# A change to a kernel

A Trainium2 kernel in raw Bass. Each change is traced through the code before it is run; then its result is given, and at the end why.

## The inputs

The reference program's inputs, by name, type and shape:

~~~text
x: float32 [128, 768]
src: int32 [2176]
dst: int32 [2176]
edge_attr_256: float32 [2176, 256]
L0_gnn_Wn: float32 [768, 768]
L0_gnn_bn: float32 [768]
L0_gnn_We: float32 [768, 256]
L0_gnn_be: float32 [768]
L0_gnn_W1: float32 [3, 768, 1536]
L0_gnn_b1: float32 [3, 768]
L0_gnn_ln_g: float32 [3, 768]
L0_gnn_ln_b: float32 [3, 768]
L0_gnn_W2: float32 [3, 768, 768]
L0_gnn_b2: float32 [3, 768]
L0_gnn_Wqkv: float32 [2304, 768]
L0_gnn_bqkv: float32 [2304]
L0_gnn_Wo: float32 [768, 768]
L0_gnn_bo: float32 [768]
L1_gnn_W: float32 [64, 64]
L1_gnn_attn_l: float32 [1, 12, 64]
L1_gnn_attn_r: float32 [1, 12, 64]
L1_gnn_W_res: float32 [64, 64]
L2_gnn_W1: float32 [768, 768]
L2_gnn_att_src1: float32 [768]
L2_gnn_att_dst1: float32 [768]
L2_gnn_b1: float32 [768]
L2_gnn_W2: float32 [768, 768]
L2_gnn_att_src2: float32 [768]
L2_gnn_att_dst2: float32 [768]
L2_gnn_b2: float32 [768]
L3_gnn_W1: float32 [768, 1024]
L3_gnn_a_src1: float32 [4, 256]
L3_gnn_a_dst1: float32 [4, 256]
L3_gnn_b1: float32 [1024]
L3_gnn_g1: float32 [1024]
L3_gnn_be1: float32 [1024]
L3_gnn_Wr1: float32 [768, 1024]
L3_gnn_br1: float32 [1024]
L3_gnn_W2: float32 [1024, 768]
L3_gnn_a_src2: float32 [1, 768]
L3_gnn_a_dst2: float32 [1, 768]
L3_gnn_b2: float32 [768]
L3_gnn_g2: float32 [768]
L3_gnn_be2: float32 [768]
L3_gnn_Wr2: float32 [1024, 768]
L3_gnn_br2: float32 [768]
~~~

## The kernel

This version passes the check below. Parts that the changes do not touch are left out, as marked.

~~~python
import concourse.bass as bass
from concourse import mybir
from contextlib import ExitStack
F32 = mybir.dt.float32
BF16 = mybir.dt.bfloat16
F32R = mybir.dt.float32r
I32 = mybir.dt.int32
ALU = mybir.AluOpType
ACT = mybir.ActivationFunctionType
AX = mybir.AxisListType
P = 128
D = 768
DE = 256
E = 2176
EC = E // P
KC = D // P
HALF = D // 2
HC = 3
LAYERS = 3
H0, DH = 8, 96
H1, O1 = 12, 64
H3, O3 = 4, 256
D3 = H3 * O3
K3 = D3 // P
SLOPE = 0.2
EPS = 1e-5
MASKED = -1e30
UNIT = 1536
REGION = 9
RING = 2 * REGION
U_WN, U_WE, U_LAYER, U_Q, U_K, U_V, U_WO, U_C1, U_C2 = 0, 3, 9, 36, 39, 42, 45, 48, 51
U_G1, U_R1, U_G2, U_R2, U_END = 54, 58, 62, 66, 70
PRELUDE = 4
EDGE_CUTS = [0, 6, 12, EC]
EDGE_PARTS = len(EDGE_CUTS) - 1
# ... lines 36 to 72 left out
ROW_LEN = [sum(n for _, n in g) for g in ROWS]
ROW_COLS = [n // P for n in ROW_LEN]
# ... lines 75 to 80 left out
COL_BE, COL_C1B, COL_G1G, COL_G1B, COL_LNG = 0, KC, 2 * KC, 2 * KC + K3, 2 * KC + 2 * K3
COL_LNB = COL_LNG + LAYERS * KC
COL_R1B = COL_LNB + LAYERS * KC
COLS = COL_R1B + K3
# ... lines 85 to 91 stand in the diff
def gnn_kernel(nc, x_in, src_in, dst_in, edge_in, stream_in, cols_in, rows_in, blk_in, blka_in, att_in, out):
    ctx = ExitStack()
    with ctx:
        def sb(name, shape, dt=F32):
            return ctx.enter_context(nc.sbuf_tensor(name, shape, dt))
        sems = {}
        def sem(name):
            if name not in sems:
                sems[name] = ctx.enter_context(nc.semaphore(name))
            return sems[name]
        def sb_under(name, shape, parts):
            with nc.sbuf_tensor(name, shape, F32) as whole:
                pass
            return whole, [sb(*p) for p in parts]
# ... lines 106 to 114 left out
        cols = sb("cols", [P, COLS])
        warm = sb("warm", [P, 512], BF16)
        ident = sb("ident", [P, P])
        identb = sb("identb", [P, P], BF16)
        onesf = sb("onesf", [P, P])
# ... lines 120 to 126 stand in the diff
        mask1 = sb("mask1", [P, 4, P], BF16)
        mask2 = sb("mask2", [P, 4, P], BF16)
        deg = sb("deg", [P, 1])
        degB = sb("degB", [P, P])
# ... lines 131 to 144 stand in the diff
        mhalf = sb("mhalf", [P, 1])
        rstd = sb("rstd", [P, 1])
        small = sb("small", [P, 64])
        bd = sb("bd", [P, 2 * P])
        blk = sb("blk", [P, 2 * O1])
        blka = sb("blka", [O1, 2 * O1 + 2 * H1])
        wlr = sb("wlr", [P, 2 * H1])
        RG = 2 * H1 * P + 4 * D + 4 * H0 * P - D
        with nc.sbuf_tensor("edge_parts", [P, EC * (2 * P + DE)], F32R) as edge_parts:
            pass
        region, (_, act_parts) = sb_under("region", [P, RG], [
            ("region_head", [P, RG - 6 * D], F32), ("act_parts", [P, 6 * D], F32R)])
        deep_high, deep_low = (act_parts[:, i * D3:(i + 1) * D3].rearrange("p (k n) -> p k n", k=K3) for i in (1, 2))
# ... lines 158 to 163 stand in the diff
        src_edge = edge_parts[:, EC * P:EC * (2 * P + DE)].rearrange("p (k n) -> p k n", k=EC)
        E0 = (REGION - 3) * UNIT
        features = ring[:, E0:E0 + EC * DE].rearrange("p (k n) -> p k n", k=EC)
        features_low = lows_r[:, E0:E0 + EC * DE].rearrange("p (k n) -> p k n", k=EC)
        assert EC * DE <= 3 * UNIT
# ... lines 169 to 179 left out
        e12 = part(A0, H1 * P).rearrange("p (h n) -> p h n", h=H1)
# ... lines 181 to 191 left out
        bank = [ctx.enter_context(nc.psum_tensor(f"bank{i}", [P, 512], F32)) for i in range(8)]
        A, T, G = bank[0:4], bank[4:6], bank[6:8]
        NB = [G[0], G[1], A[0], A[1]]
        hidden_banks = [A[0:2] if l % 2 == 0 else G for l in range(LAYERS)]
        spare_banks = [G if l % 2 == 0 else A[0:2] for l in range(LAYERS)]
# ... lines 197 to 201 left out
        def _(sp):
# ... lines 203 to 206 left out
            def load_edges(i):
                k = slice(EDGE_CUTS[i], EDGE_CUTS[i + 1])
                sp.dma_start(features[:, k, :], edge_in[:, k, :]).then_inc(sem(f"edges{i}_in"), 16)
            def load_vectors(name):
                at, n = ATT_AT[name]
                sp.dma_start(att[name], att_in[:, at:at + n].partition_broadcast(P)).then_inc(sem(name + "_att_in"), 16)
            sp.dma_start(x[:, :], x_in).then_inc(sem("x_in"), 16)
            load(0, place(0), 0)
            sp.dma_start(edge_idx[:, EC:2 * EC], dst_in).then_inc(sem("dst_in"), 16)
            sp.dma_start(edge_idx[:, 0:EC], src_in).then_inc(sem("src_in"), 16)
            sp.dma_start(rows_f, rows_in).then_inc(sem("rows_in"), 16)
# ... lines 218 to 220 left out
            sp.dma_start(blka[:, :], blka_in).then_inc(sem("blka_in"), 16)
            sp.dma_start(cols[:, :], cols_in).then_inc(sem("cols_in"), 16)
# ... lines 223 to 225 left out
            at = col = 0
            for g in range(2):
                sp.dma_start(scratch[:, at:at + ROW_LEN[g]].rearrange("j (p c) -> p j c", c=ROW_COLS[g]),
                             parts[:, :, col:col + ROW_COLS[g]]).then_inc(sem("row_scratch"), 16)
                at += ROW_LEN[g]
                col += ROW_COLS[g]
            for j in range(REGION):
                if j < PRELUDE:
                    sp.wait_ge(sem(f"weights{j}_in"), 16)
# ... lines 235 to 242 stand in the diff
                                     scratch[:, g * ROW_LEN[0]:g * ROW_LEN[0] + ROW_LEN[g]]
                                     ).then_inc(sem("rows_ready"), 16)
            sp.dma_start(blk[:, :], blk_in).then_inc(sem("blk_in"), 16)
            load_vectors("c1")
            def layer_read(l, j):
                sp.wait_ge(sem("hidden_read" if j < 6 else "update_read"),
# ... lines 249 to 254 left out
            def follow(u):
                j = u % REGION
                sp.wait_ge(sem(f"weights{j}_in"), 16 * (u // REGION - (0 if j < PRELUDE else 1)))
# ... lines 258 to 263 left out
            for u in range(U_C1, U_C2):
                sp.wait_ge(sem(f"weights{u % REGION}_in"), 16 * (U_Q // REGION + (1 if u % REGION < PRELUDE else 0)))
# ... lines 266 to 301 left out
        def _(pool):
# ... lines 303 to 305 left out
            pool.memset(onesf[:, :], 1.0).then_inc(sem("constants"), 1)
            pool.memset(ones3[:, :], 1.0).then_inc(sem("constants"), 1)
# ... lines 308 to 321 left out
            def subtract_high(l, j):
                u = slice(j * UNIT, (j + 1) * UNIT)
                pool.wait_ge(sem("weight_high"), REGION * l + (j + 1))
# ... lines 325 to 341 left out
        def _(pe):
            def keep_warm(bank_, n):
                for _ in range(n):
# ... lines 345 to 355 stand in the diff
            def products(u0, bank_, lhsT, chunks, half, w, ks, ready=None, stop=False):
                for k in ks:
                    b = (half * chunks + k) * w
# ... lines 359 to 379 left out
            def late_products(u0, bank_, parts_, chunks, half, w, passes=("high", "low"), ready=None, ks=None,
                              stop=False, after_rows=False):
                high, low = parts_
# ... lines 383 to 402 left out
            def late_project(u0, banks, parts_, done, row=None, at=0, ready=None, more=None):
                for half in range(2):
                    mm = late_products(u0, banks[half], parts_, KC, half, HALF, ready=ready if half == 0 else None,
                                       stop=row is None, after_rows=row is None)
                    if row is not None:
                        mm = add_row(banks[half], row, at + half * HALF, HALF)
# ... lines 409 to 414 stand in the diff
                        pe.wait_ge(sem("actT"), n + k // HC)
                return ready
            def transposes(src, banks, done, per=HC, n=KC):
                for c in range(n):
                    mm = pe.transpose(banks[c // per][:, (c % per) * P:(c % per + 1) * P],
# ... lines 420 to 442 stand in the diff
            pe.wait_ge(sem("ident"), 1)
# ... lines 444 to 465 stand in the diff
                    for k in range(2):
                        o = place(U_WE) + k * D + c * P
# ... lines 468 to 510 stand in the diff
            def low_products(bank_, b0, xs, ks):
                for k in ks:
                    _, low, _, ready = xs[k]
                    b = b0 + k * HALF
# ... lines 515 to 518 left out
            def after(*waits):
                def ready():
                    for name, value in waits:
# ... lines 522 to 528 stand in the diff
                        after(*([("agg_high", 2 * l + (1 + k // HC))] if k % HC == 0 else [])),
# ... lines 530 to 536 stand in the diff
                    first_rows(spare_banks[l], "b1", (l + 1) * D, HALF, stop=True)
                keep_warm(T[0], W_NORM - (5 if l + 1 < LAYERS else 3))
                for c in range(KC):
# ... lines 540 to 549 left out
                xs = [(hid_high[:, k, :], hid_low[:, k, :],
                       after(("hid_high", KC * l + (k + 1))),
                       after(("hid_low", 2 * l + (1 + k // HC)))) for k in range(KC)]
                for half in range(2):
                    high_products(l, A[2 + half], (2 * 2 * KC + half * KC) * HALF, xs).then_inc(sem("update_read"), 1)
                for part_ in range(2):
                    for half in range(2):
                        mm = low_products(A[2 + half], (2 * 2 * KC + half * KC) * HALF, xs,
# ... lines 558 to 564 stand in the diff
                layer(l)
            for half in range(2):
                if half == 1:
                    first_rows(A[0:2], "bqkv", 0, HALF)
                pe.wait_ge(sem("nodes"), 2 * LAYERS + half + 1)
                for c in range(HC):
                    cc = half * HC + c
                    mm = pe.transpose(T[half][:, c * P:(c + 1) * P], nodes[:, cc * P:(cc + 1) * P], ident[:, :])
                mm.then_inc(sem("actT_psum"), 1)
# ... lines 574 to 613 left out
            for half in range(2):
                pe.wait_ge(sem("attended"), half + 1)
                for c in range(HC):
                    cc = half * HC + c
# ... lines 618 to 621 left out
            def x_transposes(n):
                keep_warm(G[0], W_BLOCK)
                for half in range(2):
                    pe.wait_ge(sem("x_ready"), 2 * n + half + 1)
                    for c in range(HC):
                        cc = half * HC + c
                        mm = pe.transpose(T[half][:, c * P:(c + 1) * P], x[:, cc * P:(cc + 1) * P], ident[:, :])
                    mm.then_inc(sem("actT_psum"), 1)
# ... lines 630 to 633 left out
            pe.wait_ge(sem("masks"), 2)
# ... lines 635 to 758 left out
            late_products(U_G1, A[1], (act_high, act_low), KC, 1, 512, ["low"], stop=True).then_inc(sem("g1_proj"), 1)
# ... lines 760 to 790 left out
            def tail_products(which, ks=range(K3)):
                for k in ks:
                    b = (K3 + k) * HALF
                    u, at = U_R2 + b // UNIT, b % UNIT
                    wh, wl = high_place(u) + at, place(u) + at
                    if which == "low weights":
                        if (u, at) in TAIL_LOWS:
                            pe.wait_ge(sem("tail_low"), TAIL_LOWS.index((u, at)) + 1)
# ... lines 799 to 811 left out
            pe.matmul(A[2][:, 0:HALF], ident[:, :], x[:, 0:HALF], start=False, stop=True).then_inc(sem("r2_proj"), 1)
# ... lines 813 to 823 left out
            tail_products("low weights").then_inc(sem("r2_proj"), 1)
        @block.scalar
        def _(act):
            def copy_actT(n):
                for half in range(2):
                    act.wait_ge(sem("actT_psum"), n + half + 1)
                    act.copy(actT[:, half * HC:(half + 1) * HC, :].rearrange("p k n -> p (k n)"),
                             T[half][:, 0:HALF]).then_inc(sem("actT"), 1)
            def high_part(l, j):
# ... lines 833 to 866 stand in the diff
                for j in range(early):
                    high_part(l + 1, j)
                for dst, done in ((hid_high, "hid_high"), (hidT, "hid_full")):
# ... lines 870 to 877 left out
            act.wait_ge(sem("cols_in"), 16)
# ... lines 879 to 885 left out
            def late_high(u):
                act.wait_ge(sem(f"weights{u % REGION}_in"), 16 * (u // REGION + (1 if u % REGION < PRELUDE else 0)))
# ... lines 888 to 894 left out
            for half in range(2):
                act.wait_ge(sem("k_proj"), half + 1)
                act.copy(k_nat[:, half * HALF:(half + 1) * HALF], A[2 + half][:, 0:HALF]).then_inc(sem("k_nat"), 1)
# ... lines 898 to 1005 left out
            def pair_raw(p):
                act.wait_ge(sem("conv_logits"), CONV["g1"] + p + 1)
                for h in range(2):
                    ins = act.activation(e4[:, 2 * p + h, :], G[0][:, h * P:(h + 1) * P], ACT.Identity,
                                         bias=small[:, H3 + 2 * p + h:H3 + 2 * p + h + 1])
                ins.then_inc(sem("conv_raw"), 1)
            def pair_exponentials(p):
                act.wait_ge(sem("conv_max"), CONV["g1"] + p + 1)
                for h in range(2 * p, 2 * p + 2):
                    ins = act.activation(e4[:, h, :], e4[:, h, :], ACT.Exp, bias=small[:, 8 + h:9 + h])
# ... lines 1016 to 1032 left out
            for c in range(K3):
                if c % 2 == 0:
                    act.wait_ge(sem("g1_normT_psum"), c // 2 + 1)
                act.activation(hidT[:, c, :], NB[c // 2][:, (c % 2) * P:(c % 2 + 1) * P], ACT.Relu,
                               bias=cols[:, COL_G1B + c:COL_G1B + c + 1],
                               scale=cols[:, COL_G1G + c:COL_G1G + c + 1]).then_inc(sem("g1_relu"), 1)
# ... lines 1039 to 1047 left out
        def _(v):
            done = [0]
            def step(ins):
                done[0] = done[0] + 1
                ins.then_inc(sem("vector_step"), 1)
                v.wait_ge(sem("vector_step"), done[0])
            v.wait_ge(sem("iotas"), 2)
            v.tensor_scalar(ident[:, :], iota_i[:, 0:P], 0.0, None, ALU.is_equal).then_inc(sem("ident"), 1)
            step(v.tensor_copy(colf[:, :], iota_i[:, P:2 * P]))
            v.wait_ge(sem("rows_in"), 16)
            step(v.tensor_copy(parts[:, 0, :], rows_f[:, :]))
            step(v.tensor_tensor(rows_r[:, :], rows_f[:, :], parts[:, 0, :], ALU.subtract))
# ... lines 1060 to 1065 stand in the diff
            cb = colf[:, :].unsqueeze(1).broadcast_to([P, EC, P])
            v.tensor_tensor(dst_hot, edge_f[:, EC:2 * EC].unsqueeze(2).broadcast_to([P, EC, P]), cb,
# ... lines 1068 to 1075 stand in the diff
                v.tensor_tensor(lows_r[:, u], ring[:, u], highs_r[:, u].bitcast(F32), ALU.subtract
                                ).then_inc(sem("weight_low"), 1)
            def feature_low(i):
                k = slice(EDGE_CUTS[i], EDGE_CUTS[i + 1])
# ... lines 1080 to 1117 stand in the diff
            def row_stats(n):
                row_variance()
                v.wait_ge(sem("ln_rstd"), n + 1)
            def normalise(dst, src):
# ... lines 1122 to 1124 left out
            def half_of(t, half):
                return t[:, half * HC:(half + 1) * HC, :].rearrange("p k n -> p (k n)")
            def low_copies(n, banks, high, low, high_ready, done):
                for half in range(2):
# ... lines 1129 to 1153 stand in the diff
                                    half_of(agg_high, half).bitcast(F32), ALU.subtract).then_inc(sem("agg_low"), 1)
                for j in (3, 4, 5):
                    low_part(l, j)
                hb = hidden_banks[l]
                for half in range(2):
                    v.wait_ge(sem("hidden_proj"), 2 * l + (half + 1))
# ... lines 1160 to 1170 stand in the diff
                    v.tensor_tensor(half_of(hid_low, half), half_of(hidT, half),
                                    half_of(hid_high, half).bitcast(F32), ALU.subtract).then_inc(sem("hid_low"), 1)
                for half in range(2):
                    v.wait_ge(sem("update_proj"), 2 * l + (half + 1))
                    nh = nodes[:, half * HALF:(half + 1) * HALF]
                    v.tensor_tensor(nh, A[2 + half][:, 0:HALF], nh, ALU.add).then_inc(sem("nodes"), 1)
# ... lines 1177 to 1183 left out
            def weigh(name, u0, blocks=range(2 * KC)):
                v.wait_ge(sem(name + "_att_in"), 16)
                for b in blocks:
                    half, k = b // KC, b % KC
                    u = u0 + b * HALF // UNIT
                    if b * HALF % UNIT == 0 or b == blocks[0]:
                        v.wait_ge(sem(f"weights{u % REGION}_in"),
                                  16 * (u // REGION + (1 if u % REGION < PRELUDE else 0)))
                    at = place(u) + b * HALF % UNIT
# ... lines 1193 to 1202 left out
                v.tensor_tensor(watt[name][:, :, 0:DST + 1:DST].rearrange("p k i -> p i k"), wpart[:, :, 0, :],
                                wpart[:, :, 1, :], ALU.add).then_inc(sem(name + "_watt"), 1)
# ... lines 1205 to 1208 left out
            v.wait_ge(sem("nodes"), 2 * LAYERS + 2)
            step(v.tensor_tensor(x[:, :], x[:, :], nodes[:, :], ALU.add))
            v.wait_ge(sem("actT_psum"), 2 * LAYERS + 4)
            def scaled_q(half):
                v.wait_ge(sem("q_proj"), half + 1)
                v.tensor_scalar(q_nat[:, half * HALF:(half + 1) * HALF], A[half][:, 0:HALF], DH ** -0.5, None,
                                ALU.mult).then_inc(sem("q_nat"), 1)
# ... lines 1216 to 1230 left out
            for b in range(2):
# ... lines 1232 to 1234 left out
                v.tensor_tensor(prob[:, 4 * b:4 * b + 4, :], sc,
                                small[:, 16 + 4 * b:20 + 4 * b].unsqueeze(2).broadcast_to([P, 4, P]),
                                ALU.subtract).then_inc(sem("score_shift"), 1)
            for b in range(2):
# ... lines 1239 to 1244 stand in the diff
                for q in range(2):
                    v.tensor_copy(bd[q * O1:(q + 1) * O1, i * P + q * O1:i * P + (q + 1) * O1],
                                  blk[q * O1:(q + 1) * O1, i * O1:(i + 1) * O1]).then_inc(sem("bd"), 1)
            for b in range(2):
                v.wait_ge(sem("attn_psum"), b + 1)
                v.tensor_tensor(norm[:, b * HALF:(b + 1) * HALF].rearrange("p (h n) -> p h n", h=4),
                                A[b][:, 0:HALF].rearrange("p (h n) -> p h n", h=4),
                                small[:, 32 + 4 * b:36 + 4 * b].unsqueeze(2).broadcast_to([P, 4, DH]),
                                ALU.mult).then_inc(sem("attended"), 1)
# ... lines 1254 to 1270 left out
            def head_maximum(b):
                v.wait_ge(sem("b1_raw"), b + 1)
                step(leaky(e12[:, 4 * b:4 * b + 4, :]))
                v.tensor_reduce(small[:, 16 + 4 * b:20 + 4 * b], e12[:, 4 * b:4 * b + 4, :], AX.X, ALU.max,
                                negate=True).then_inc(sem("b1_max"), 1)
            def head_sums(b):
# ... lines 1277 to 1283 stand in the diff
                v.wait_ge(sem("vector_step"), done[0])
                step(v.tensor_scalar(dn, dn, 1e-16, None, ALU.max))
                v.reciprocal(dn, dn).then_inc(sem("b1_recip"), 1)
# ... lines 1287 to 1293 left out
            for h in range(8, H1):
                ins = v.tensor_scalar(e12[:, h, :], e12[:, h, :], small[:, 32 + h:33 + h], None, ALU.mult)
            ins.then_inc(sem("b1_last_alpha"), 1)
# ... lines 1297 to 1308 left out
            def attention(heads, name, guard, in_logits=(), in_exponentials=(), weighed_in_logits=(),
                          under_logits=None):
                if name in watt:
# ... lines 1312 to 1314 left out
                    ins = v.tensor_copy(pair_l[DST:DST + 1, :], G[1][DST:DST + 1, 0:P])
                elif heads == 1:
                    ins = v.tensor_scalar(diag4[:, 0, :], ident[:, :], small[:, 0:1], None, ALU.mult)
                else:
                    ins = v.tensor_tensor(diag4[:, :, :], ident[:, :].unsqueeze(1).broadcast_to([P, heads, P]),
# ... lines 1320 to 1334 left out
                for h in range(heads):
                    ins = v.tensor_tensor_reduce(e4[:, h, :], e4[:, h, :], cnt_self[:, :], 1.0, 0.0, ALU.mult,
# ... lines 1337 to 1343 left out
                for h in range(heads):
                    ins = v.tensor_scalar(e4[:, h, :], e4[:, h, :], small[:, 16 + h:17 + h], None, ALU.mult)
# ... lines 1346 to 1490 left out
    cols = np.concatenate([columns(a[n]) for n in ("L0_gnn_be", "L2_gnn_b1", "L3_gnn_g1", "L3_gnn_be1",
                                                   "L0_gnn_ln_g", "L0_gnn_ln_b", "L3_gnn_br1")], axis=1)
# ... lines 1493 to 1500 left out
    blka = np.concatenate([W, W, a["L1_gnn_attn_l"][0].T, a["L1_gnn_attn_r"][0].T], axis=1)
# ... lines 1502 to 1520 left out
~~~

## The check

Each version is built for the chip and then run in the instruction-level simulator with its race detector on. The run must end, and the outputs must be finite and agree with the reference within bounds. A version can fail by a data race, a semaphore race, a deadlock, NaN or inf, wrong values, a read of memory that it has not written, or a refusal by the build. The simulator fills memory that was never written with NaN and refuses most reads of bytes that still belong to an earlier tile.

## Change 1, to the kernel above

~~~diff
--- before.py
+++ after.py
@@ -85,7 +85,7 @@
 ATT_AT = {"c1": (0, 2 * D), "c2": (2 * D, 2 * D), "g1": (4 * D, 2 * D3), "g2": (4 * D + 2 * D3, 2 * D)}
 CONV = {"c1": 0, "c2": 1, "g1": 2, "g2": 4}
 CONV_H = {"c1": 0, "c2": 2, "g1": 4, "g2": 6}
-W_START, W_WEIGHTS, W_EDGES, W_ROWS, W_NORM, W_PROB, W_BLOCK, W_COPY, W_B1 = 6, 3, 3, 4, 10, 4, 12, 2, 6
+W_START, W_WEIGHTS, W_EDGES, W_COUNTS, W_NORM, W_PROB, W_BLOCK, W_COPY, W_B1 = 6, 3, 3, 2, 10, 4, 12, 2, 6
 DST = 32
 TERMS = {"c1": 1, "c2": 2}
 GAIN2_AT = 6 * D + 2 * D3
@@ -120,7 +120,8 @@
         edge_idx = sb("edge_idx", [P, 2 * EC], I32)
         edge_f = sb("edge_f", [P, 2 * EC])
         iota_i = sb("iota_i", [P, 2 * P], I32)
-        cnt = sb("cnt", [P, P])
+        graph_sum = sb("graph_sum", [P, P + DE])
+        cnt, edge_sum = graph_sum[:, 0:P], graph_sum[:, P:P + DE]
         cnt_self = sb("cnt_self", [P, P])
         cntT = sb("cntT", [P, P])
         mixT = sb("mixT", [P, P])
@@ -131,14 +132,14 @@
         x = sb("x", [P, D])
         nodes = sb("nodes", [P, D])
         actT = sb("actT", [P, KC, P])
-        hidT = sb("hidT", [P, K3, P])
-        norm = sb("norm", [P, D3])
-        edge_sum = norm[:, 0:DE]
-        edge_sumT = norm[:, DE:2 * DE].rearrange("p (k n) -> p k n", k=2)
-        h_nat = sb("h_nat", [P, D3])
+        hidT, (bias_high,) = sb_under("hidT", [P, K3, P], [("bias_high", [P, D], F32R)])
+        norm, (first_high,) = sb_under("norm", [P, D3], [("first_high", [P, KC, P], F32R)])
+        h_nat, (bias_low, ones_r) = sb_under("h_nat", [P, D3], [("bias_low", [P, D], F32R), ("ones_r", [P, P], F32R)])
+        edge_sumT = hidT[:, KC:K3, :]
         pair = sb("pair", [P, 2, D])
         agg_full = pair[:, 0, :].rearrange("p (k n) -> p k n", k=KC)
         edge_term = pair[:, 1, :].rearrange("p (k n) -> p k n", k=KC)
+        node_bias = pair[0:1, 0, :]
         stats = sb("stats", [P, 12])
         mv = sb("mv", [P, 2])
         veps = sb("veps", [P, 1])
@@ -158,6 +159,7 @@
         assert 3 * D3 <= 4 * D
         agg_high, agg_low, hid_high, hid_low, act_high, act_low = (
             act_parts[:, i * D:(i + 1) * D].rearrange("p (k n) -> p k n", k=KC) for i in range(6))
+        act_highs = [act_high if l else first_high for l in range(LAYERS)]
         def part(at, n):
             return region[:, at:at + n]
         dst_hot = edge_parts[:, 0:EC * P].rearrange("p (k n) -> p k n", k=EC)
@@ -235,8 +237,9 @@
                 if j == REGION - 3:
                     sp.wait_ge(sem("edge_sums"), 1)
                 load(PRELUDE + j, j * UNIT, j)
-                if j == 0:
+                if j == 1:
                     load(3, place(3), 3)
+                if j == 2:
                     sp.wait_ge(sem("row_scratch"), 32)
                     for g in range(2):
                         sp.dma_start(row3[ROW_BASE[g]:ROW_BASE[g] + 3, 0:ROW_LEN[g]],
@@ -345,11 +348,11 @@
                     pe.matmul(bank_[:, :], warm[:, 0:P], warm[:, :], start=True, stop=True)
             def arrived(u, j):
                 pe.wait_ge(sem(f"weights{j}_in"), 16 * (u // REGION + (1 if j < PRELUDE else 0)))
-            def add_row(dst, name, at, n, start=False, stop=True):
+            def add_row(dst, name, at, n, start=False, stop=True, open_group=False):
                 g, off = ROW_AT[name]
                 b = ROW_BASE[g]
                 return pe.matmul(dst[:, 0:n], ones3[b:b + 3, :], row3[b:b + 3, bass.ds(at + off, n)],
-                                 start=start, stop=stop)
+                                 start=start, stop=stop, skip_group_check=open_group)
             def first_rows(banks, name, at, w, stop=False):
                 for half in range(2):
                     add_row(banks[half], name, at + half * w, w, start=True, stop=stop)
@@ -409,6 +412,12 @@
                     mm.then_inc(sem(done), 1)
                     if more is not None:
                         more(half)
+            def node_bias_row(half):
+                pe.wait_ge(sem("bias_low"), 1)
+                w = slice(half * HALF, (half + 1) * HALF)
+                pe.matmul(A[half][:, 0:HALF], ones_r[0:1, :], bias_high[0:1, w], start=False, stop=False)
+                pe.matmul(A[half][:, 0:HALF], ones_r[0:1, :], bias_low[0:1, w], start=False, stop=True
+                          ).then_inc(sem("node_proj"), 1)
             def halves_of_actT(n):
                 def ready(k):
                     if k % HC == 0:
@@ -420,23 +429,29 @@
                                       src[:, c * P:(c + 1) * P], ident[:, :])
                     if c % per == per - 1:
                         mm.then_inc(sem(done), 1)
-            def edge_counts():
-                for k in range(EC):
-                    mm = pe.matmul(G[0][:, 0:P], dst_hot[:, k, :], src_edge[:, k, 0:P], start=(k == 0), stop=True,
-                                   skip_group_check=True)
-                mm.then_inc(sem("cnt_psum"), 1)
-            def edge_sums(i, low=False):
+            def graph_sums(i):
+                pe.wait_ge(sem("features_high"), i + 1)
                 for k in range(EDGE_CUTS[i], EDGE_CUTS[i + 1]):
-                    mm = pe.matmul(A[2][:, 0:DE], dst_hot[:, k, :],
-                                   features_low[:, k, :] if low else src_edge[:, k, P:P + DE],
-                                   start=(k == 0 and not low), stop=True, skip_group_check=True)
-                return mm
-            def edge_highs(i):
-                pe.wait_ge(sem("features_high"), i + 1)
-                edge_sums(i)
+                    pe.matmul(A[2][:, 0:P + DE], dst_hot[:, k, :], src_edge[:, k, :], start=(k == 0), stop=True,
+                              skip_group_check=True)
             def edge_lows(i):
                 pe.wait_ge(sem("features_low"), i + 1)
-                return edge_sums(i, low=True)
+                for k in range(EDGE_CUTS[i], EDGE_CUTS[i + 1]):
+                    mm = pe.matmul(A[2][:, P:P + DE], dst_hot[:, k, :], features_low[:, k, :], start=False, stop=True,
+                                   skip_group_check=True)
+                return mm
+            def node_transposes(half, l):
+                pe.wait_ge(sem("nodes"), 2 * l + (half + 1))
+                for c in range(HC):
+                    cc = half * HC + c
+                    mm = pe.transpose(T[half][:, c * P:(c + 1) * P], nodes[:, cc * P:(cc + 1) * P], ident[:, :])
+                mm.then_inc(sem("actT_psum"), 1)
+            def node_mix(half, l):
+                for c in range(HC):
+                    cc = half * HC + c
+                    mm = pe.matmul(spare_banks[l][half][:, c * P:(c + 1) * P], nodes[:, cc * P:(cc + 1) * P],
+                                   mixT[:, :], start=True, stop=True)
+                mm.then_inc(sem("agg_psum"), 1)
             pe.wait_ge(sem("warm"), 1)
             keep_warm(A[3], W_START)
             pe.wait_ge(sem("x_in"), 16)
@@ -444,22 +459,18 @@
             transposes(x, T, "actT_psum")
             keep_warm(A[3], W_WEIGHTS)
             pe.wait_ge(sem("constants"), 2)
+            pe.wait_ge(sem("ones_r"), 1)
             for half in range(2):
                 products(U_WN, A[half], actT, KC, half, HALF, range(KC), None if half else halves_of_actT(1))
+                node_bias_row(half)
+            node_transposes(0, 0)
             pe.wait_ge(sem("one_hots"), 2)
-            edge_counts()
-            edge_highs(0)
-            edge_highs(1)
+            graph_sums(0)
+            node_transposes(1, 0)
+            graph_sums(1)
             edge_lows(0)
-            pe.wait_ge(sem("cnt"), 1)
-            pe.transpose(G[1][:, 0:P], cnt[:, :], ident[:, :]).then_inc(sem("graph_T"), 1)
             edge_lows(1)
-            edge_highs(2)
-            pe.wait_ge(sem("cntT"), 1)
-            pe.matmul(A[3][:, 0:P], onesf[:, :], cntT[:, :], start=True, stop=True)
-            pe.wait_ge(sem("blka_in"), 16)
-            pe.matmul(A[3][:, P:P + 2 * H1], blka[:, 0:P], blka[:, P:P + 2 * H1], start=True, stop=True
-                      ).then_inc(sem("wlr_psum"), 1)
+            graph_sums(2)
             edge_lows(2).then_inc(sem("edge_sums"), 1)
             def edge_projection(cs):
                 for c in cs:
@@ -468,43 +479,38 @@
                         mm = pe.matmul(A[2 + c // HC][:, (c % HC) * P:(c % HC + 1) * P], ring[:, o:o + P],
                                        edge_sumT[:, k, :], start=(k == 0), stop=(k == 1))
                 mm.then_inc(sem("edge_proj"), 1)
-            keep_warm(T[0], W_EDGES)
+            keep_warm(A[3], W_EDGES)
             pe.wait_ge(sem("edge_sum"), 1)
-            pe.transpose(G[1][:, 0:P], edge_sum[:, 0:P], ident[:, :])
-            pe.transpose(G[1][:, P:2 * P], edge_sum[:, P:2 * P], ident[:, :]).then_inc(sem("graph_T"), 1)
-            keep_warm(T[0], W_EDGES)
+            pe.transpose(G[1][:, 0:P], cnt, ident[:, :]).then_inc(sem("graph_T"), 1)
+            pe.transpose(G[0][:, 0:P], edge_sum[:, 0:P], ident[:, :])
+            pe.transpose(G[0][:, P:2 * P], edge_sum[:, P:2 * P], ident[:, :]).then_inc(sem("graph_T"), 1)
+            keep_warm(A[3], W_COUNTS)
+            pe.wait_ge(sem("blka_in"), 16)
+            pe.wait_ge(sem("cntT"), 1)
+            pe.matmul(A[3][:, 0:P], onesf[:, :], cntT[:, :], start=True, stop=True)
+            pe.matmul(A[3][:, P:P + 2 * H1], blka[:, 0:P], blka[:, P:P + 2 * H1], start=True, stop=True
+                      ).then_inc(sem("wlr_psum"), 1)
             pe.wait_ge(sem("edge_sumT"), 1)
+            arrived(U_WE, U_WE)
+            edge_projection(range(HC))
+            pe.wait_ge(sem("mixT"), 1)
+            for half in range(2):
+                node_mix(half, 0)
             pe.wait_ge(sem("degB"), 1)
             pe.wait_ge(sem("wlr"), 1)
-            arrived(U_WE, U_WE)
-            edge_projection(range(HC))
-            keep_warm(T[0], W_ROWS)
-            pe.wait_ge(sem("rows_ready"), 32)
-            for half in range(2):
-                add_row(A[half], "bn", half * HALF, HALF).then_inc(sem("node_proj"), 1)
             edge_projection(range(HC, KC))
             def fronts(l):
                 for half in range(2):
-                    pe.wait_ge(sem("nodes"), 2 * l + (half + 1))
-                    for c in range(HC):
-                        cc = half * HC + c
-                        mm = pe.transpose(T[half][:, c * P:(c + 1) * P], nodes[:, cc * P:(cc + 1) * P], ident[:, :])
-                    mm.then_inc(sem("actT_psum"), 1)
-                    for c in range(HC):
-                        cc = half * HC + c
-                        mm = pe.matmul(spare_banks[l][half][:, c * P:(c + 1) * P], nodes[:, cc * P:(cc + 1) * P],
-                                       mixT[:, :], start=True, stop=True)
-                    mm.then_inc(sem("agg_psum"), 1)
-            pe.wait_ge(sem("mixT"), 1)
-            fronts(0)
-            def high_products(l, bank_, b0, xs):
+                    node_transposes(half, l)
+                    node_mix(half, l)
+            def high_products(l, bank_, b0, xs, opens=False):
                 for k, (high, _, ready, _) in enumerate(xs):
                     b = b0 + k * HALF
                     ready()
                     if b % UNIT == 0 or k == 0:
                         layer_unit(l, b // UNIT)
                     pe.matmul(bank_[:, 0:HALF], high, highs_r[:, b:b + HALF],
-                              start=False, stop=True, skip_group_check=True)
+                              start=opens and k == 0, stop=True, skip_group_check=True)
                     mm = pe.matmul(bank_[:, 0:HALF], high, lows_r[:, b:b + HALF],
                                    start=False, stop=True, skip_group_check=True)
                 return mm
@@ -522,7 +528,7 @@
                         pe.wait_ge(sem(name), value)
                 return ready
             def layer(l):
-                xs = [(act_high[:, k, :], act_low[:, k, :],
+                xs = [(act_highs[l][:, k, :], act_low[:, k, :],
                        after(*([("act_high", 2 * l + (1 + k // HC))] if k % HC == 0 else [])),
                        after(*([("act_low", 2 * l + (1 + k // HC))] if k % HC == 0 else []))) for k in range(KC)]
                 xs += [(agg_high[:, k, :], agg_low[:, k, :],
@@ -530,7 +536,10 @@
                         after(*([("agg_low", 2 * l + (1 + k // HC))] if k % HC == 0 else []))) for k in range(KC)]
                 for half in range(2):
                     b0 = half * 2 * KC * HALF
-                    high_products(l, hidden_banks[l][half], b0, xs).then_inc(sem("hidden_read"), 1)
+                    high_products(l, hidden_banks[l][half], b0, xs, opens=l == 0).then_inc(sem("hidden_read"), 1)
+                    if l == 0:
+                        pe.wait_ge(sem("rows_ready"), 32)
+                        add_row(hidden_banks[l][half], "b1", half * HALF, HALF, open_group=True)
                     low_products(hidden_banks[l][half], b0, xs, range(2 * KC)).then_inc(sem("hidden_proj"), 1)
                 first_rows(A[2:4], "b2", l * D, HALF, stop=True)
                 if l + 1 < LAYERS:
@@ -558,7 +567,6 @@
                                           range(part_ * HC, (part_ + 1) * HC))
                         if part_ == 1:
                             mm.then_inc(sem("update_proj"), 1)
-            first_rows(hidden_banks[0], "b1", 0, HALF, stop=True)
             layer(0)
             for l in range(1, LAYERS):
                 fronts(l)
@@ -833,34 +841,62 @@
                 act.wait_ge(sem(f"weights{j}_in"), 16 * l + (32 if j < PRELUDE else 16))
                 u = slice(j * UNIT, (j + 1) * UNIT)
                 act.copy(highs_r[:, u], ring[:, u]).then_inc(sem("weight_high"), 1)
+            for a in range(2):
+                n = ROW_COLS[0]
+                full = D // n
+                act.dma_start(node_bias[:, 0:full * n] if a == 0 else node_bias[:, full * n:D],
+                              rows_in[0:full, 0:n] if a == 0 else rows_in[full:full + 1, 0:D - full * n]
+                              ).then_inc(sem("node_bias_in"), 16)
+            act.wait_ge(sem("constants"), 1)
+            act.copy(ones_r[:, :], onesf[:, :]).then_inc(sem("ones_r"), 1)
             copy_actT(0)
-            for i in range(EDGE_PARTS):
+            act.wait_ge(sem("node_bias_in"), 32)
+            act.copy(bias_high[0:1, :], node_bias).then_inc(sem("bias_high"), 1)
+            def feature_high(i):
                 k = slice(EDGE_CUTS[i], EDGE_CUTS[i + 1])
                 act.wait_ge(sem(f"edges{i}_in"), 16)
                 act.copy(src_edge[:, k, P:P + DE], features[:, k, :]).then_inc(sem("features_high"), 1)
+            def copy_nodes(half):
+                act.wait_ge(sem("node_proj"), half + 1)
+                act.copy(nodes[:, half * HALF:(half + 1) * HALF], A[half][:, 0:HALF]).then_inc(sem("nodes"), 1)
+            def node_high(l, half):
+                s = slice(half * HC, (half + 1) * HC)
+                act.wait_ge(sem("actT_psum"), 2 * l + (3 + half))
+                act.copy(act_highs[l][:, s, :].rearrange("p k n -> p (k n)"), T[half][:, 0:HALF]
+                         ).then_inc(sem("act_high"), 1)
+            def aggregate_high(l, half):
+                s = slice(half * HC, (half + 1) * HC)
+                act.wait_ge(sem("agg_full"), 2 * l + (half + 1))
+                act.copy(agg_high[:, s, :].rearrange("p k n -> p (k n)"),
+                         agg_full[:, s, :].rearrange("p k n -> p (k n)")).then_inc(sem("agg_high"), 1)
+            copy_nodes(0)
+            feature_high(0)
+            feature_high(1)
+            copy_nodes(1)
+            node_high(0, 0)
+            feature_high(2)
+            node_high(0, 1)
             high_part(0, 0)
+            act.wait_ge(sem("edge_sums"), 1)
+            act.copy(graph_sum[:, :], A[2][:, 0:P + DE]).then_inc(sem("edge_sum"), 1)
+            high_part(0, 1)
+            act.wait_ge(sem("graph_T"), 2)
+            act.copy(edge_sumT.rearrange("p k n -> p (k n)"), G[0][:, 0:2 * P]).then_inc(sem("edge_sumT"), 1)
             act.wait_ge(sem("wlr_psum"), 1)
             act.copy(degB[:, :], A[3][:, 0:P]).then_inc(sem("degB"), 1)
             act.copy(wlr[:, :], A[3][:, P:P + 2 * H1]).then_inc(sem("wlr"), 1)
-            act.wait_ge(sem("edge_sums"), 1)
-            act.copy(edge_sum[:, :], A[2][:, 0:DE]).then_inc(sem("edge_sum"), 1)
-            act.wait_ge(sem("graph_T"), 2)
-            act.copy(edge_sumT[:, :, :].rearrange("p k n -> p (k n)"), G[1][:, 0:2 * P]
-                     ).then_inc(sem("edge_sumT"), 1)
-            high_part(0, 1)
-            high_part(0, 2)
             def layer(l):
-                for half in range(2):
-                    s = slice(half * HC, (half + 1) * HC)
-                    act.wait_ge(sem("actT_psum"), 2 * l + (3 + half))
-                    act.copy(act_high[:, s, :].rearrange("p k n -> p (k n)"), T[half][:, 0:HALF]
-                             ).then_inc(sem("act_high"), 1)
-                for half in range(2):
-                    s = slice(half * HC, (half + 1) * HC)
-                    act.wait_ge(sem("agg_full"), 2 * l + (half + 1))
-                    act.copy(agg_high[:, s, :].rearrange("p k n -> p (k n)"),
-                             agg_full[:, s, :].rearrange("p k n -> p (k n)")).then_inc(sem("agg_high"), 1)
-                for j in range(3, REGION):
+                if l == 0:
+                    high_part(l, 2)
+                    aggregate_high(l, 0)
+                    high_part(l, 3)
+                    aggregate_high(l, 1)
+                else:
+                    for half in range(2):
+                        node_high(l, half)
+                    for half in range(2):
+                        aggregate_high(l, half)
+                for j in range(3 if l else 4, REGION):
                     high_part(l, j)
                 act.wait_ge(sem("hidden_proj"), 2 * l + 1)
                 early = 1 if l == 0 else 3
@@ -1060,6 +1096,9 @@
             step(v.tensor_copy(parts[:, 1, :], rows_r[:, :]))
             step(v.tensor_tensor(rows_f[:, :], rows_r[:, :], parts[:, 1, :], ALU.subtract))
             v.tensor_copy(parts[:, 2, :], rows_f[:, :]).then_inc(sem("row_parts"), 1)
+            v.wait_ge(sem("bias_high"), 1)
+            v.tensor_tensor(bias_low[0:1, :], node_bias, bias_high[0:1, :].bitcast(F32), ALU.subtract
+                            ).then_inc(sem("bias_low"), 1)
             v.wait_ge(sem("src_in"), 16)
             v.wait_ge(sem("dst_in"), 16)
             step(v.tensor_copy(edge_f[:, :], edge_idx[:, :]))
@@ -1068,8 +1107,6 @@
                             ALU.is_equal).then_inc(sem("one_hots"), 1)
             v.tensor_tensor(src_edge[:, :, 0:P], edge_f[:, 0:EC].unsqueeze(2).broadcast_to([P, EC, P]), cb,
                             ALU.is_equal).then_inc(sem("one_hots"), 1)
-            v.wait_ge(sem("ident"), 1)
-            v.tensor_copy(identb[:, :], ident[:, :]).then_inc(sem("identb"), 1)
             def low_part(l, j):
                 v.wait_ge(sem("weight_high"), REGION * l + (j + 1))
                 u = slice(j * UNIT, (j + 1) * UNIT)
@@ -1080,38 +1117,6 @@
                 v.wait_ge(sem("features_high"), i + 1)
                 v.tensor_tensor(features_low[:, k, :], features[:, k, :], src_edge[:, k, P:P + DE].bitcast(F32),
                                 ALU.subtract).then_inc(sem("features_low"), 1)
-            def copy_nodes(half):
-                v.wait_ge(sem("node_proj"), half + 1)
-                v.tensor_copy(nodes[:, half * HALF:(half + 1) * HALF], A[half][:, 0:HALF]).then_inc(sem("nodes"), 1)
-            feature_low(0)
-            v.wait_ge(sem("cnt_psum"), 1)
-            v.tensor_copy(cnt[:, :], G[0][:, 0:P]).then_inc(sem("cnt"), 1)
-            feature_low(1)
-            v.wait_ge(sem("cnt"), 1)
-            step(v.tensor_reduce(deg[:, :], cnt[:, :], AX.X, ALU.add))
-            v.wait_ge(sem("graph_T"), 1)
-            v.tensor_copy(cntT[:, :], G[1][:, 0:P]).then_inc(sem("cntT"), 1)
-            v.wait_ge(sem("cntT"), 1)
-            feature_low(2)
-            v.scalar_tensor_tensor(mixT[:, :], ident[:, :], deg[:, 0:1], cntT[:, :], ALU.mult, ALU.add
-                                   ).then_inc(sem("mixT"), 1)
-            step(v.tensor_tensor(cnt_self[:, :], cnt[:, :], ident[:, :], ALU.add))
-            for m, edges in ((mask1, cnt), (mask2, cnt_self)):
-                v.tensor_scalar(m[:, :, :], edges[:, :].unsqueeze(1).broadcast_to([P, 4, P]), 0.5, MASKED,
-                                ALU.is_lt, ALU.mult).then_inc(sem("masks"), 1)
-            low_part(0, 0)
-            copy_nodes(0)
-            copy_nodes(1)
-            v.wait_ge(sem("cols_in"), 16)
-            v.wait_ge(sem("degB"), 1)
-            for c in range(KC):
-                if c % HC == 0:
-                    v.wait_ge(sem("edge_proj"), c // HC + 1)
-                ins = v.scalar_tensor_tensor(edge_term[:, c, :], degB[:, :], cols[:, COL_BE + c:COL_BE + c + 1],
-                                             A[2 + c // HC][:, (c % HC) * P:(c % HC + 1) * P], ALU.mult, ALU.add)
-                if c % HC == HC - 1:
-                    ins.then_inc(sem("edge_term"), 1)
-            low_part(0, 1)
             def row_variance():
                 step(v.bn_aggr(mv[:, :], stats[:, :]))
                 v.tensor_scalar(veps[:, :], mv[:, 1:2], EPS, None, ALU.add).then_inc(sem("ln_var"), 1)
@@ -1129,25 +1134,52 @@
                     v.wait_ge(sem(high_ready), n + half + 1)
                     v.tensor_tensor(half_of(low, half), banks[half][:, 0:HALF], half_of(high, half).bitcast(F32),
                                     ALU.subtract).then_inc(sem(done), 1)
+            def add_edges(l, half):
+                v.wait_ge(sem("edge_term"), half + 1)
+                v.wait_ge(sem("agg_psum"), 2 * l + (half + 1))
+                v.tensor_tensor(half_of(agg_full, half), spare_banks[l][half][:, 0:HALF],
+                                half_of(edge_term, half), ALU.add).then_inc(sem("agg_full"), 1)
+            def node_low(l, half):
+                v.wait_ge(sem("act_high"), 2 * l + (1 + half))
+                v.tensor_tensor(half_of(act_low, half), T[half][:, 0:HALF],
+                                half_of(act_highs[l], half).bitcast(F32),
+                                ALU.subtract).then_inc(sem("act_low"), 1)
+            def edge_terms(half):
+                v.wait_ge(sem("edge_proj"), half + 1)
+                for c in range(half * HC, (half + 1) * HC):
+                    ins = v.scalar_tensor_tensor(edge_term[:, c, :], degB[:, :], cols[:, COL_BE + c:COL_BE + c + 1],
+                                                 A[2 + half][:, (c % HC) * P:(c % HC + 1) * P], ALU.mult, ALU.add)
+                ins.then_inc(sem("edge_term"), 1)
+            feature_low(0)
+            feature_low(1)
+            v.wait_ge(sem("one_hots"), 2)
+            node_low(0, 0)
+            feature_low(2)
+            node_low(0, 1)
+            low_part(0, 0)
+            v.wait_ge(sem("edge_sum"), 1)
+            step(v.tensor_reduce(deg[:, :], cnt, AX.X, ALU.add))
+            v.wait_ge(sem("graph_T"), 1)
+            v.tensor_copy(cntT[:, :], G[1][:, 0:P]).then_inc(sem("cntT"), 1)
+            v.wait_ge(sem("cntT"), 1)
+            v.scalar_tensor_tensor(mixT[:, :], ident[:, :], deg[:, 0:1], cntT[:, :], ALU.mult, ALU.add
+                                   ).then_inc(sem("mixT"), 1)
+            low_part(0, 1)
+            v.wait_ge(sem("cols_in"), 16)
+            v.wait_ge(sem("degB"), 1)
             def layer(l):
-                def add_edges(half):
-                    v.wait_ge(sem("edge_term"), half + 1)
-                    v.wait_ge(sem("agg_psum"), 2 * l + (half + 1))
-                    v.tensor_tensor(half_of(agg_full, half), spare_banks[l][half][:, 0:HALF],
-                                    half_of(edge_term, half), ALU.add).then_inc(sem("agg_full"), 1)
-                def node_low(half):
-                    v.wait_ge(sem("act_high"), 2 * l + (1 + half))
-                    v.tensor_tensor(half_of(act_low, half), T[half][:, 0:HALF],
-                                    half_of(act_high, half).bitcast(F32),
-                                    ALU.subtract).then_inc(sem("act_low"), 1)
-                node_low(0)
-                add_edges(0)
-                if l > 0:
+                if l == 0:
+                    edge_terms(0)
+                    add_edges(l, 0)
+                    low_part(l, 2)
+                    edge_terms(1)
+                    add_edges(l, 1)
+                else:
+                    node_low(l, 0)
+                    add_edges(l, 0)
                     low_part(l, 1)
-                add_edges(1)
-                node_low(1)
-                if l == 0:
-                    low_part(l, 2)
+                    add_edges(l, 1)
+                    node_low(l, 1)
                 for half in range(2):
                     v.wait_ge(sem("agg_high"), 2 * l + (half + 1))
                     v.tensor_tensor(half_of(agg_low, half), half_of(agg_full, half),
@@ -1160,11 +1192,14 @@
                     step(v.bn_stats(stats[:, 6 * half:6 * half + 6], hb[half][:, 0:HALF]))
                     if half == 0:
                         low_part(l, 6)
-                        low_part(l, 7)
+                        if l > 0:
+                            low_part(l, 7)
                 row_stats(l)
                 for a, b in ((0, P), (P, HALF), (HALF, D)):
                     normalise(norm[:, a:b], hb[a // HALF][:, a % HALF:a % HALF + b - a]
                               ).then_inc(sem("hidden_norm"), 1)
+                if l == 0:
+                    low_part(l, 7)
                 low_part(l + 1, 0)
                 for half in range(2):
                     v.wait_ge(sem("hid_full"), KC * l + HC * (half + 1))
@@ -1239,6 +1274,11 @@
                 v.wait_ge(sem("prob"), b + 1)
                 step(v.tensor_reduce(small[:, 24 + 4 * b:28 + 4 * b], prob[:, 4 * b:4 * b + 4, :], AX.X, ALU.add))
             step(v.reciprocal(small[:, 32:40], small[:, 24:32]))
+            v.tensor_copy(identb[:, :], ident[:, :]).then_inc(sem("identb"), 1)
+            step(v.tensor_tensor(cnt_self[:, :], cnt, ident[:, :], ALU.add))
+            for m, edges in ((mask1, cnt), (mask2, cnt_self[:, :])):
+                v.tensor_scalar(m[:, :, :], edges.unsqueeze(1).broadcast_to([P, 4, P]), 0.5, MASKED,
+                                ALU.is_lt, ALU.mult).then_inc(sem("masks"), 1)
             v.wait_ge(sem("blk_in"), 16)
             v.wait_ge(sem("bd_zero"), 1)
             for i in range(2):
@@ -1277,7 +1317,7 @@
                 v.wait_ge(sem("b1_exp"), b + 1)
                 dn = small[:, 32 + 4 * b:36 + 4 * b]
                 for h in range(4 * b, 4 * b + 4):
-                    ins = v.tensor_tensor_reduce(e12[:, h, :], e12[:, h, :], cnt[:, :], 1.0, 0.0, ALU.mult, ALU.add,
+                    ins = v.tensor_tensor_reduce(e12[:, h, :], e12[:, h, :], cnt, 1.0, 0.0, ALU.mult, ALU.add,
                                                  small[:, 32 + h:33 + h])
                     done[0] += 1
                     ins.then_inc(sem("vector_step"), 1)
~~~

### Trace

1. The diff, in order.
 - Constants: `W_ROWS` goes and `W_COUNTS` comes.
 - `graph_sum` holds `cnt` and `edge_sum`.
 - `hidT`, `norm` and `h_nat` are made by `sb_under` over `bias_high`, `first_high`, and `bias_low` with `ones_r`. `edge_sumT` moves to `hidT[:, KC:K3, :]`, and `node_bias` is row 0 of `pair`.
 - `act_highs[0]` becomes `first_high`.
 - sp: the unit 3 load and the row3 reads move later.
 - PE: `open_group`, `node_bias_row`, merged `graph_sums` in A[2], early node transposes in T, transposes in G[0] and G[1], wlr in A[3], `opens=l == 0`.
 - ACT: two DMAs, rounded bias, node copies, new order of copies.
 - DVE: `bias_low`, new order, `edge_terms` by halves, masks moved after the softmax sums.

2. Start with the new layout. `sb_under` enters and leaves `nc.sbuf_tensor(name, shape, F32) as whole`, then returns `whole, [sb(*p) for p in parts]`. The whole tensor is released before the parts are allocated, and nothing pads up to its end. The existing call relies on the reuse: region_head is RG - 6*D and act_parts is 6*D, so its parts sum to exactly RG. Do the new calls fill their wholes? K3 = 1024/128 = 8 and D3 = 1024.
 - hidT: 1024 floats whole, part 768. 256 floats are left uncovered.
 - norm: 1024 whole, first_high 6*128 = 768. 256 uncovered.
 - h_nat: 1024 whole, parts 768 + 128 = 896. 128 uncovered.

3. Addresses in floats per partition, with hidT at a: bias_high a..a+768 remains allocated. The next allocation is the norm whole, at a+768..a+1792, then first_high at a+768..a+1536. h_nat begins at a+1536, bias_low fills a+1536..a+2304, ones_r a+2304..a+2432, and pair starts at a+2432. This follows from the same release-and-reuse on which `act_parts` inside `region`, and edge_parts under region, depend. hidT's own range is a..a+1024, so hidT chunks 6 and 7 lie at a+768..a+1024.

4. What is in those chunks? `edge_sumT = hidT[:, KC:K3, :]` is chunks 6 and 7, so a+768..a+1024. That is first_high chunks 0 and 1. Apart from bias_high (chunks 0 to 5) it looks separate, but its neighbour is first_high. Are the lives disjoint in time?
 - ACT: `node_high(0, 0)` writes first_high chunks 0..2 and sets act_high 1. Later, after `act.wait_ge(sem("graph_T"), 2)`, `act.copy(edge_sumT..., G[0][:, 0:2 * P])` writes 256 floats per partition.
 - PE: `edge_projection` reads edge_sumT. Then `layer(0)` reads `act_highs[l][:, k, :]` in `high_products`, for k = 0 and 1 among others.
 No later writer restores chunks 0 and 1 before layer 0 reads them. The lives overlap.

5. Is the clobber unordered, which would make it a race? DVE's `node_low(0, 0)` reads first_high before `feature_low(2)`, which raises features_low to 3. PE's `edge_lows(2)` waits for 3 and raises edge_sums. ACT waits edge_sums, makes edge_sum, PE transposes, graph_T reaches 2, and only then does ACT write edge_sumT. The Trainium skill's PSUM page calls the ScalarE and VectorE queues strict FIFO. The old first_high write was awaited by that DVE read (act_high 1), so it too precedes the overwrite. PE waits `edge_sumT` at 1 before `layer(0)`. Thus the overwrite is ordered on every side, yet the value is replaced.

6. Effect: act_low chunks 0 and 1 hold T minus the original rounded value, while the high operand is the transposed edge sum. In layer 0, 256 of the 768 node columns feed the hidden projection with edge sums in their place. All are finite. It touches both halves and every later layer. Could LayerNorm hide it? It normalises a row but does not bring back the lost term.

7. Other accesses. T[0] and T[1]: `node_transposes(0, 0)` follows `halves_of_actT(1)`, which waits actT 1 and 2, so ACT has read both banks. keep_warm now targets A[3], closed by the `degB` and `wlr` waits before the second `edge_projection` writes A[3].

8. G[0] and G[1] before `node_mix(half, 0)`: ACT's G[0] read is closed by the PE wait on edge_sumT, DVE's G[1] read by the wait on cntT. A[0] and A[1] are read by ACT `copy_nodes`, which increments nodes; `node_transposes` waits nodes 1 and 2 before `opens=l == 0` restarts the bank. A[2] cols 0:384 were copied to graph_sum before transposes began. That matmul chain starts at k == 0 over all 384 columns, so the lows accumulate properly.

9. Deadlock? PE needs ones_r, which ACT makes after `constants`; the product then needs actT from ACT. node_bias_row needs bias_low, from bias_high, which ACT makes after copy_actT(0): no cycle. DVE: deg needs edge_sum, then cntT, mixT, then `low_part(0, 1)` needs weight_high 2, issued by ACT before its graph_T wait. degB needs wlr_psum, which follows cntT. ACT's aggregate_high needs agg_full, from edge_terms and node_mix. The chain runs through.

10. The node_bias DMA takes `rows_in[0:full, 0:n]` into a `[1, full*n]` slice. Element counts match; whether the builder takes unequal shapes is not shown. ROW_AT for "bn" is left out. The masks moved later still precede `pe.wait_ge(sem("masks"), 2)`, and identb's readers are among omitted lines. norm in layer 0 overwrites first_high only after hidden_proj 2, which closes that one.

11. The finding is certain on every schedule: edge_sumT lands on first_high chunks 0 and 1 because the parts under hidT fall 256 floats short. All accesses are ordered and written, so the forecast is finite wrong numbers. The shape question of step 10 is the main alternative, a refusal; the pass would need an allocator that leaves the tail of hidT free.

Verdict before the run: it gives wrong values (chance of passing: 14 in 100).

### Result

The version read memory that it had not written, or went out of bounds.

~~~text
RuntimeError: Attempt to read data for sbuf tensor first_high (id: 34) accessed memory that's potentially conflicting with
  - hidT (line 103, 
~~~

## Trying a fix

Steps 3 to 5 found it: in the message, first_high is the tensor read, hidT the conflicting one, and 103 hidT's line; the rest is cut. The repair: make the parts fill their wholes. The same shortfall lets norm reach 256 floats into h_nat and h_nat 128 into pair.

~~~diff
--- before.py
+++ after.py
@@ -133,7 +133,10 @@
         nodes = sb("nodes", [P, D])
         actT = sb("actT", [P, KC, P])
-        hidT, (bias_high,) = sb_under("hidT", [P, K3, P], [("bias_high", [P, D], F32R)])
-        norm, (first_high,) = sb_under("norm", [P, D3], [("first_high", [P, KC, P], F32R)])
-        h_nat, (bias_low, ones_r) = sb_under("h_nat", [P, D3], [("bias_low", [P, D], F32R), ("ones_r", [P, P], F32R)])
+        hidT, (bias_high, _) = sb_under("hidT", [P, K3, P], [
+            ("bias_high", [P, D], F32R), ("hidT_tail", [P, D3 - D], F32)])
+        norm, (first_high, _) = sb_under("norm", [P, D3], [
+            ("first_high", [P, KC, P], F32R), ("norm_tail", [P, D3 - D], F32)])
+        h_nat, (bias_low, ones_r, _) = sb_under("h_nat", [P, D3], [
+            ("bias_low", [P, D], F32R), ("ones_r", [P, P], F32R), ("h_nat_tail", [P, D3 - D - P], F32)])
         edge_sumT = hidT[:, KC:K3, :]
         pair = sb("pair", [P, 2, D])
~~~

Each list of parts now sums to 1024 floats, so hidT, norm, h_nat and pair occupy disjoint ranges and edge_sumT no longer touches first_high. The padding takes back 640 floats per partition. The three wholes then cost what they cost in the passing version, but graph_sum still adds 256 floats, so running out of SBUF is the main risk, since the total is not printed. A later ordering fault that the stopped run hid is the other. Chance of passing: 66 in 100.

The patched version passed the check.

The run confirms that the padded parts fit in SBUF and that no fault remains under the check; it was not made on a chip. The patch cures the fault by making the byte ranges disjoint, adds no order, and gives up only the 640 floats. Giving `edge_sumT` its own part under `hidT` would mend that overlap too. No run tested the `norm` and `h_nat` pads alone.

## Why change 1 failed

The check's text decides the case: the simulator refuses most reads of bytes that still belong to an earlier tile. Before the change `hidT`, `norm` and `h_nat` were plain `sb` allocations of full size, so nothing could start inside them.

A chip would be harmed too: by the code's order, edge sums replace 256 of the 768 rounded node columns before layer 0 multiplies them (not run).

The trace in hindsight. Steps 2 to 5 reach the cause, and their counts hold.

Step 11 chose the wrong outcome. Step 6 describes what a chip would compute, but the check does not get that far. Step 11 says "All accesses are ordered and written, so the forecast is finite wrong numbers". It assumed that ordered, written bytes are readable under any tensor name, so it looked for the fault in the outputs. The simulator stops at the refused read, before any output is compared.

Step 2 also counted the shortfalls of `norm` and `h_nat`, but the trace did not follow them to the tensors behind. The patched version closes both as well.

Step 10's doubt about the `node_bias` DMA shapes is no fault under the check: the version was built and ran in the simulator until the refused read, and the patched version passed with that DMA unchanged.

To carry over. When tensors are laid under a released one, check that the parts add up to at least its full size, or the next allocation starts inside it. If two names then share bytes with overlapping lives, expect this simulator to refuse the read even where every access is ordered.
